# A change to a kernel

A Trainium2 kernel in raw Bass. Each change is traced through the code before it is run; then its result is given, and at the end why.

## The inputs

From the reference program:

~~~python
kernel_name = 'mk_xattn_ffn_d1_seqx_r8_ae4e09'
~~~

The reference program's inputs, by name, type and shape:

~~~text
x: float32 [8, 128, 128]
ctx_1024: float32 [8, 128, 128]
L0_xattn_wq: float32 [128, 128]
L0_xattn_bq: float32 [128]
L0_xattn_wk: float32 [128, 128]
L0_xattn_bk: float32 [128]
L0_xattn_wv: float32 [128, 128]
L0_xattn_bv: float32 [128]
L0_xattn_wo: float32 [128, 128]
L0_xattn_bo: float32 [128]
L0_ffn_norm_scale: float32 [128]
L0_ffn_gate_w: float32 [32, 128]
L0_ffn_gate_b: float32 [32]
L0_ffn_w1: float32 [32, 256, 128]
L0_ffn_b1: float32 [32, 256]
L0_ffn_w2: float32 [32, 128, 128]
L0_ffn_b2: float32 [32, 128]
~~~

## The kernel

This version passes the check below. Parts that the changes do not touch are left out, as marked.

~~~python
from contextlib import ExitStack
import numpy as np
import concourse.bass as bass
from concourse import mybir
F32 = mybir.dt.float32
BF16 = mybir.dt.bfloat16
I32 = mybir.dt.int32
U32 = mybir.dt.uint32
ALU = mybir.AluOpType
ACT = mybir.ActivationFunctionType
AX = mybir.AxisListType
P = 128
B = 8
D = 128
H = 16
DK = D // H
G = 4
HP = H // 2
E = 32
K = 4
FF = 128
TOK = B * P
C = 64
UNITS = 64
# ... lines 25 to 30 left out
PE_ROWS = (1, 3, 5, 7)
U = 4
ROW = D + 4
LIMIT = 7.0
ROUND = 3.0 * 2.0 ** 22
ALPHA = 1.702
EPS = 1e-5
# ... lines 38 to 46 stand in the diff
    c[:, C_TRI:C_TRI + P] = p[:, None] < p[None, :]
    c[:, C_IOTA:C_IOTA + E] = np.arange(E)
    c[:, C_BASE:C_BASE + E] = TOK * np.arange(E)
    b, k = np.meshgrid(np.arange(B), np.arange(K), indexing="ij")
    c[:, C_CODE:C_CODE + B * K] = (b * P * K + k).reshape(-1)[None, :] + K * p[:, None]
    c[:, C_P] = p
    c[:, C_DUMMY:C_DUMMY + TILES] = K * TOK + C * E + P * np.arange(TILES)[None, :] + p[:, None]
# ... lines 54 to 69 stand in the diff
    def sem(name):
        return ctx.enter_context(nc.semaphore(name))
    with ctx:
        routed = nc.dram_tensor("routed", (E * TOK, ROW), F32, kind="Internal").ap()
        returned = nc.dram_tensor("returned", (K * TOK + C * E + TILES * P, D), F32, kind="Internal").ap()
        x_sb = sb("x_sb", [P, B, D])
        xbo = sb("xbo", [P, B, D])
        cT_all = sb("cT_all", [P, B, P])
        yT_all = sb("yT_all", [P, B, P])
        wq_sb = sb("wq_sb", [P, D])
        wkv_sb = sb("wkv_sb", [P, 2 * D])
        wo_sb = sb("wo_sb", [P, D])
        bo_sb = sb("bo_sb", [P, D])
        sc_sb = sb("sc_sb", [P, D])
        gate_sb = sb("gate_sb", [P, E])
        gb_sb = sb("gb_sb", [P, E])
        g_sb = sb("g_sb", [P, E])
        cst = sb("cst", [P, C_END])
# ... lines 88 to 90 left out
        b_res = sb("b_res", [3 * E, 2, 2 * FF + D])
        b_part = sb("b_part", [3 * E, 3, 2 * FF + D], BF16)
# ... lines 93 to 101 stand in the diff
        st1 = sb("st1", [P, B, 6])
        mv1 = sb("mv1", [P, B, 2])
        ve1 = sb("ve1", [P, B])
        rs1 = sb("rs1", [P, B])
        half_neg = sb("half_neg", [P, B])
        y_all = sb("y_all", [P, B, D])
        kT_sb = sb("kT_sb", [P, B, P])
        qm = sb("qm", [P, B, GH, P])
# ... lines 110 to 117 stand in the diff
        on = sb("on", [P, D])
        onT = sb("onT", [P, P])
        x2 = sb("x2", [P, B, D])
        st2 = sb("st2", [P, 6])
        mv2 = sb("mv2", [P, 2])
        ve2 = sb("ve2", [P, 1])
        rs2 = sb("rs2", [P, 1])
# ... lines 125 to 127 left out
        ve3 = sb("ve3", [P, B])
        rs3 = sb("rs3", [P, B])
# ... lines 130 to 140 stand in the diff
        w_all = sb("w_all", [P, B, K])
# ... lines 142 to 150 stand in the diff
        nt = sb("nt", [UNITS, E])
        ones_e = sb("ones_e", [UNITS, E])
        incl = sb("incl", [UNITS, E])
        excl = sb("excl", [UNITS, E])
        past = sb("past", [UNITS, E])
# ... lines 156 to 176 left out
        dest_all = sb("dest_all", [P, TILES], U32)
        fin = w12_sb[:, :, :].rearrange("p e c -> p (e c)")[:, 0:B * K * D].rearrange("p (b k d) -> p b k d", b=B, k=K)
        acc = y_all
        y_slots = [pT[:, i // 2, 1, 2 * (i % 2):2 * (i % 2) + 2, :] for i in range(U)]
# ... lines 181 to 195 stand in the diff
        v_mm = sem("v_mm")
        qa_done = sem("qa_done")
# ... lines 198 to 203 stand in the diff
        wqkv_ld = sem("wqkv_ld")
        ln_ld = sem("ln_ld")
# ... lines 206 to 209 left out
        const_set = sem("const_set")
        pool_set = sem("pool_set")
# ... lines 212 to 217 left out
        xbo_done = sem("xbo_done")
# ... lines 219 to 224 left out
        v_done = sem("v_done")
# ... lines 226 to 232 left out
        o_mm = sem("o_mm")
        rden_done = sem("rden_done")
        on_done = sem("on_done")
        onT_mm = sem("onT_mm")
        onT_done = sem("onT_done")
        wo_mm = sem("wo_mm")
        x2_done = sem("x2_done")
        st2_done = sem("st2_done")
        mv2_done = sem("mv2_done")
        ve2_done = sem("ve2_done")
        rs2_done = sem("rs2_done")
        tmp_done = sem("tmp_done")
        code_set = sem("code_set")
        tT_mm = sem("tT_mm")
        tT_done = sem("tT_done")
        gate_mm = sem("gate_mm")
# ... lines 249 to 260 stand in the diff
        mv3_done = sem("mv3_done")
        ve3_done = sem("ve3_done")
# ... lines 263 to 265 left out
        wsub_done = sem("wsub_done")
        ew_done = sem("ew_done")
# ... lines 268 to 274 stand in the diff
        plan_mm = sem("plan_mm")
        tab_done = sem("tab_done")
# ... lines 277 to 311 left out
        def load_kept(engine, b):
            src = returned[0:K * TOK, :].rearrange("(b p k) d -> b p k d", k=K, p=P)
# ... lines 314 to 317 left out
        def weighted_sum(engine, bs):
            engine.wait_ge(w_done, 1)
            engine.wait_ge(xr_done, B)
            for k in range(K):
                for b in bs:
# ... lines 323 to 326 left out
                    engine.scalar_tensor_tensor(out=acc[:, b, :], in0=fin[:, b, k, :], scalar=w_all[:, b, k:k + 1],
                                                in1=acc[:, b, :] if k else xr[:, b, :],
                                                op0=ALU.mult, op1=ALU.add).then_inc(acc_done[b], 1)
        @block.sync
        def _(sp):
            x_rows = x.rearrange("(b p) d -> p b d", p=P)
            ctx_rows = ctxT.rearrange("i (b t) -> i b t", b=B)
            sp.dma_start(x_sb[:, 0:4, :], x_rows[:, 0:4]).then_inc(x_ld[0], 16)
            sp.dma_start(x_sb[:, 4:8, :], x_rows[:, 4:8]).then_inc(x_ld[1], 16)
            sp.dma_start(cst[:, :], consts).then_inc(cst_ld, 16)
# ... lines 337 to 343 stand in the diff
            sp.dma_start(b_sb[:, :], b12).then_inc(bias_ld, 16)
            sp.dma_start(routed.rearrange("(e r) c -> r e c", e=E)[0:C], blank).then_inc(filled, 16)
            sp.wait_ge(c_ld[1], 16)
            sp.wait_ge(yT_done, 2)
            for j in range(B):
                e0, e1 = j * E // B, (j + 1) * E // B
# ... lines 350 to 357 stand in the diff
                    if d == 0:
                        sp.wait_ge(tab_done, 3)
                    row_d = table(sp, mybir.EngineType.SP, 1, FIRST + 4 * d, 4, E * TOK - C)
# ... lines 361 to 365 left out
                if q >= U:
                    sp.wait_ge(xa_ld[q % U], 32 * (q // U))
                for h in range(2):
                    sp.dma_start(xt[0:C, 2 * q + h, :], routed[bass.ds(row_q[h], C), :]).then_inc(xa_ld[q % U], 16)
                if q % 2 == 1 and q < SINGLES - 1:
                    load_starts(sp, (q + 1) // 2)
                if d >= 0:
                    if d >= 2:
                        sp.wait_ge(xb_ld[d % 2], 32 * (d // 2))
                    for h in range(2):
                        sp.dma_start(xt[C:P, 2 * q + h, :], routed[bass.ds(row_d[2 + h], C), :]).then_inc(xb_ld[d % 2], 16)
            for i in range(U):
                sp.wait_ge(back[i], 32 * (PAIRS // U))
            for b in (0, 2, 4, 6):
                load_kept(sp, b)
            for b in (0, 2, 4, 6):
                store_out(sp, b)
            sp.wait_ge(out_st, 16 * B)
        @block.gpsimd
        def _(pool):
            pool.memset(half_neg[:, :], -0.5).then_inc(pool_set, 1)
# ... lines 387 to 393 stand in the diff
                pool.wait_ge(ve1_done, h + 1)
                pool.tensor_tensor(rs1[:, 4 * h:4 * h + 4], ve1[:, 4 * h:4 * h + 4], half_neg[:, 0:4],
# ... lines 396 to 407 stand in the diff
            pool.tensor_copy(b_part[:, 0, :], b_sb[:, :]).then_inc(bsplit, 1)
            pool.wait_ge(bsplit, 1)
            pool.tensor_tensor(b_res[:, 0, :], b_sb[:, :], b_part[:, 0, :], ALU.subtract).then_inc(bsplit, 1)
# ... lines 411 to 413 left out
            pool.tensor_tensor(b_res[:, 1, :], b_res[:, 0, :], b_part[:, 1, :], ALU.subtract).then_inc(bsplit, 1)
            pool.wait_ge(bsplit, 4)
            pool.tensor_copy(b_part[:, 2, :], b_res[:, 1, :]).then_inc(bsplit, 1)
            pool.wait_ge(bsplit, 5)
            pool.wait_ge(btab_set, 3)
# ... lines 419 to 449 stand in the diff
                pool.wait_ge(ysb_done, q + 1)
                pool.wait_ge(code_done, q + 1)
                pool.sem_inc(pool_turn, 1)
                for h in range(2):
                    pool.indirect_dma_start(
                        out=returned,
                        out_offset=bass.IndirectOffsetOnAxis(ap=dest_all[:, 2 * q + h:2 * q + h + 1], axis=0),
                        in_=y_slots[q % U][:, h, :], in_offset=None).then_inc(back[q % U], 16)
        @block.scalar
        def _(act):
            act.dma_start(bo_sb[:, :], bo.to_broadcast([P, D])).then_inc(ln_ld, 16)
            act.dma_start(sc_sb[:, :], scale.to_broadcast([P, D])).then_inc(ln_ld, 16)
            act.dma_start(gb_sb[:, :], gate_b.to_broadcast([P, E])).then_inc(ln_ld, 16)
            def copy(dst, src):
                return act.activation(dst, src, ACT.Copy)
            for h in range(2):
# ... lines 466 to 479 stand in the diff
                copy(v_ext[:, r % 2, :, 0:DK], v_ps.rearrange("p (h d) -> p h d", h=H)).then_inc(v_done, 1)
            def exp_half(half, r):
                act.wait_ge(st_mm[half], r + 1)
# ... lines 483 to 520 stand in the diff
                if q < PAIRS - 1:
                    act.wait_ge(xtT_mm, q + 2)
                    copy(xtT[:, 1 - par, :, :], bank[5 - par][:, 0:2 * P]).then_inc(xtT_done, 1)
                if 1 <= q < PAIRS + 1:
                    act.wait_ge(hidT_mm, q)
                    copy(hidT[:, 1 - par, :, :], bank[7 - par][:, 0:2 * P]).then_inc(hidT_done, 1)
                if q < PAIRS:
                    act.wait_ge(glu_done, q + 1)
                    act.activation(sg[:, par, :, :], glu[:, par, :, :], ACT.Sigmoid, scale=ALPHA).then_inc(sg_done, 1)
                if q >= 2:
# ... lines 531 to 533 left out
                    copy(y_slots[(q - 2) % U], bank[2 + par][:, 0:2 * D]).then_inc(ysb_done, 1)
# ... lines 535 to 539 left out
            def spread_weights(j):
                if j == 0:
                    act.wait_ge(w_done, 1)
                for m in (2 * j, 2 * j + 1):
                    r, k = m // K, m % K
                    act.activation(diag_w[:, r, k, :], ident, ACT.Copy,
                                   scale=w_all[:, PE_ROWS[r], k:k + 1]).then_inc(diag_w_done, 1)
# ... lines 547 to 560 left out
            for i, b in enumerate(PE_ROWS):
                act.wait_ge(weighed_mm, i + 1)
                copy(acc[:, b, :], bank[i][:, 0:D]).then_inc(acc_done[b], K)
                store_out(act, b)
        @block.tensor
        def _(pe):
            def busy(k, b=7):
                for _ in range(k):
                    pe.matmul(bank[b], ones_bf[:, :], ones_bf[:, None, :].to_broadcast([P, 4, P]), start=True, stop=True)
            pe.wait_ge(const_set, 1)
            busy(20)
            pe.wait_ge(cst_ld, 16)
            for b in range(B):
                if b % 4 == 0:
                    pe.wait_ge(y_done, b + 4)
# ... lines 576 to 592 stand in the diff
                return pe.matmul(bank[g][:, j * P:(j + 1) * P], qm[group(g), r, j, :], kT_sb[group(g), r, :],
                                 start=True, stop=True)
            def shift(g, j):
                pe.matmul(bank[g][:, j * P:(j + 1) * P], sel[group(g), j, :], mT_sb[group(g), :], start=True, stop=False)
# ... lines 597 to 599 left out
            def scores_block(half, row_plain, row_shifted):
                mine, other = (2 * half, 2 * half + 1), (2 - 2 * half, 3 - 2 * half)
                last = None
                for i in range(2 * GH):
                    if row_plain is not None and i < GH:
                        for g in mine:
                            last = plain(g, row_plain, i)
                        if i == GH - 1:
                            last.then_inc(s_mm[half], 1)
                    if row_shifted is not None:
# ... lines 610 to 614 left out
                        if i == 2 * GH - 1:
                            last.then_inc(st_mm[1 - half], 1)
            def weigh_values(half, par):
                for g in range(2):
                    for j in range(GH):
                        ins = pe.matmul(bank[7][32 * j:32 * j + 32, (2 * half + g) * P:(2 * half + g + 1) * P],
                                        v_ext[:, par, GH * (2 * half + g) + j, :], pT[:, half, g, j, :], start=True, stop=True)
                return ins
            def idle(s):
# ... lines 624 to 649 stand in the diff
                    pe.wait_ge(qb_done, 4)
                if 0 <= b < B:
                    pe.wait_ge(exp_done[0], b + 1)
# ... lines 653 to 724 stand in the diff
                if q >= SINGLES:
# ... lines 726 to 742 left out
            def pstep(q):
                par = q % 2
# ... lines 745 to 800 left out
        def _(dve):
            dve.memset(ones_bf[:, :], 1.0).then_inc(const_set, 1)
            dve.memset(ones_f[:, :], 1.0).then_inc(const_set, 1)
            for h in range(2):
                dve.wait_ge(x_ld[h], 16)
                for b in range(4 * h, 4 * h + 4):
                    dve.bn_stats(st1[:, b, :], x_sb[:, b, :]).then_inc(st1_done, 1)
                for b in range(4 * h, 4 * h + 4):
                    dve.wait_ge(st1_done, b + 1)
                    dve.bn_aggr(mv1[:, b, :], st1[:, b, :]).then_inc(mv1_done, 1)
                dve.wait_ge(mv1_done, 4 * h + 4)
                dve.tensor_scalar(ve1[:, 4 * h:4 * h + 4], mv1[:, 4 * h:4 * h + 4, 1], EPS, None,
                                  ALU.add).then_inc(ve1_done, 1)
            for b in range(B):
                dve.wait_ge(rs1_done, b // 4 + 1)
                dve.tensor_scalar(y_all[:, b, :], x_sb[:, b, :], mv1[:, b, 0:1], rs1[:, b:b + 1],
# ... lines 817 to 822 stand in the diff
            def take_q(h, src):
                dve.wait_ge(qb_mm, h + 1)
                for j in range(GH // 2, GH):
                    dve.tensor_scalar(qm[:, 4 * h:4 * h + 4, j, :], src.rearrange("p (b s) -> p b s", b=4),
# ... lines 827 to 904 stand in the diff
                              ALU.add).then_inc(plan_step, 1)
            dve.tensor_copy(cnt[:, :], bank[7][0:UNITS, 0:E]).then_inc(plan_step, 1)
            dve.wait_ge(plan_step, 2)
            dve.tensor_scalar(whole[:, :], share[:, :], ROUND, None, ALU.add).then_inc(plan_step, 1)
            dve.wait_ge(plan_step, 3)
            dve.tensor_scalar(nt[:, :], whole[:, :], -ROUND, 0.0, ALU.add, ALU.max).then_inc(plan_step, 1)
            dve.wait_ge(plan_step, 4)
            dve.tensor_tensor_scan(incl[:, :], ones_e[:, :], nt[:, :], 0.0, ALU.mult, ALU.add).then_inc(plan_step, 1)
            dve.wait_ge(plan_step, 5)
            dve.tensor_tensor(excl[:, :], incl[:, :], nt[:, :], ALU.subtract).then_inc(plan_step, 1)
            dve.tensor_scalar(past[:, :], incl[:, :], cst[0:UNITS, C_P:C_P + 1], None, ALU.is_le).then_inc(plan_step, 1)
            dve.wait_ge(plan_step, 7)
            dve.tensor_reduce(ecol[:, :], past[:, :], AX.X, ALU.add).then_inc(plan_step, 1)
# ... lines 918 to 982 left out
            def pstep(q):
                par = q % 2
# ... lines 985 to 1013 left out
def kernel(x, ctx_1024, L0_xattn_wq, L0_xattn_bq, L0_xattn_wk, L0_xattn_bk, L0_xattn_wv, L0_xattn_bv,
# ... lines 1015 to 1019 left out
    b1 = np.asarray(L0_ffn_b1).reshape(E, FF, 2).transpose(0, 2, 1).reshape(E, 2 * FF)
    b2 = np.asarray(L0_ffn_b2)
    arrays = {
        "x": np.asarray(x).reshape(TOK, D),
# ... lines 1024 to 1030 stand in the diff
        "w12T": np.concatenate([w1.transpose(3, 0, 2, 1).reshape(D, E, 2 * FF),
# ... lines 1032 to 1038 stand in the diff
    args = {k: nc.dram_tensor(f"in_{k}", v.shape, mybir.dt.from_np(v.dtype), kind="ExternalInput").ap()
            for k, v in arrays.items()}
    out = nc.dram_tensor("out_0", (TOK, D), F32, kind="ExternalOutput").ap()
    build(nc, out=out, **args)
    r = run_bass_kernel_spmd(nc, [{f"in_{k}": v for k, v in arrays.items()}], core_ids=[0])
    return r.results[0]["out_0"].reshape(B, P, D)
~~~

## The check

Each version is built for the chip and then run in the instruction-level simulator with its race detector on. The run must end, and the outputs must be finite and agree with the reference within bounds. A version can fail by a data race, a semaphore race, a deadlock, NaN or inf, wrong values, a read of memory that it has not written, or a refusal by the build. The simulator fills memory that was never written with NaN and refuses most reads of bytes that still belong to an earlier tile.

## Change 1, to the kernel above

~~~diff
--- before.py
+++ after.py
@@ -38,9 +38,10 @@
 C_ID, C_TRI, C_IOTA, C_BASE, C_CODE, C_P, C_DUMMY = 0, 128, 256, 288, 320, 352, 353
 C_PAIR = C_DUMMY + TILES
 C_NEXT, C_HALF, C_PART, C_MASK = C_PAIR + 1, C_PAIR + 2, C_PAIR + 3, C_PAIR + 4
-C_BQ, C_BK, C_END = C_MASK + 4, C_MASK + 8, C_MASK + 9
+C_BQ, C_BK, C_BV, C_END = C_MASK + 4, C_MASK + 8, C_MASK + 9, C_MASK + 10
 GH = H // G
-def shape_constants(bq, bk):
+SLOTS = 3
+def shape_constants(bq, bk, bv):
     c = np.zeros((P, C_END), np.float32)
     p = np.arange(P)
     c[:, C_ID:C_ID + P] = np.eye(P)
@@ -54,16 +55,17 @@
     c[:, C_NEXT] = p + 1
     c[:, C_HALF] = p % C
     c[:, C_PART] = np.where(p < 3 * E, p % E, -1)
-    c[:, C_PAIR] = p % 32
+    c[:, C_PAIR] = p % 32 // 2
     c[:, C_MASK:C_MASK + GH] = p[:, None] // DK % GH == np.arange(GH)[None, :]
     c[p, C_BQ + p // DK % GH] = bq
     c[:, C_BK] = bk
+    c[:, C_BV] = bv
     return c
 def blank_rows():
     r = np.zeros((C, E, ROW), np.float32)
     r[:, :, D] = K * TOK + C * np.arange(E)[None, :] + np.arange(C)[:, None]
     return r
-def build(nc, x, ctxT, wqT, wkvT, bv, woT, bo, scale, gateT, gate_b, w12T, b12, blank, consts, out):
+def build(nc, x, ctxT, wqT, wkvT, woT, bo, scale, gateT, gate_b, w12T, b12, blank, consts, out):
     ctx = ExitStack()
     def sb(name, shape, dt=F32):
         return ctx.enter_context(nc.sbuf_tensor(name, shape, dt))
@@ -93,9 +95,11 @@
         bias_tab = sb("bias_tab", [P, 2 * FF + D], BF16)
         oh_first = sb("oh_first", [P, E], BF16)
         oh_unit = sb("oh_unit", [P, UNITS], BF16)
-        bv_row = sb("bv_row", [1, D])
         tri_bf = sb("tri_bf", [P, P], BF16)
-        sel = sb("sel", [P, GH, P])
+        sel = sb("sel", [P, GH, P], BF16)
+        id_bf = sb("id_bf", [P, P], BF16)
+        less_base = sb("less_base", [P, E], BF16)
+        bo_full = sb("bo_full", [P, D])
         ones_bf = sb("ones_bf", [P, P], BF16)
         ones_f = sb("ones_f", [P, P])
         ident = cst[:, C_ID:C_ID + P]
@@ -110,8 +114,10 @@
         diag_w = qm[:, 0:len(PE_ROWS), :, :]
         v_ext = sb("v_ext", [P, 2, H, 32])
         table_ahead = sb("table_ahead", [P, 1])
-        mx = sb("mx", [P, G, 32])
-        mT_sb = sb("mT_sb", [P, P])
+        mx = sb("mx", [P, G, 32], BF16)
+        mx_words = mx[:, :, :].bitcast(F32)
+        mx_parts = mx[:, :, :].rearrange("p g (c two) -> p g c two", two=2)
+        mT_sb = sb("mT_sb", [P, P], BF16)
         pT = sb("pT", [P, 2, 2, HP // 2, P])
         oT = sb("oT", [P, G, P])
         rden = sb("rden", [P, H, 1])
@@ -130,11 +136,10 @@
         a3 = sb("a3", [P, B])
         c3 = sb("c3", [P, B])
         tmp = sb("tmp", [P, D])
-        rows = sb("rows", [P, 2, K, ROW])
+        rows = sb("rows", [P, SLOTS, K, ROW])
         tT = sb("tT", [P, P])
-        top = sb("top", [P, 8])
+        top = sb("top", [P, B, 8])
         topi = sb("topi", [P, 8], U32)
-        top_all = sb("top_all", [P, B, K])
         ew = sb("ew", [P, B, K])
         sw = sb("sw", [P, B])
         rsw = sb("rsw", [P, B])
@@ -142,9 +147,8 @@
         hot = sb("hot", [P, K, E])
         m_bf = sb("m_bf", [P, E], BF16)
         m_sum = sb("m_sum", [P, E], BF16)
-        place = sb("place", [P, E])
         pl_hot = sb("pl_hot", [P, K, E])
-        pos = sb("pos", [P, 2, K], U32)
+        pos = sb("pos", [P, SLOTS, K], U32)
         cnt = sb("cnt", [UNITS, E])
         share = sb("share", [UNITS, E])
         whole = sb("whole", [UNITS, E])
@@ -181,15 +185,15 @@
         scores = [ctx.enter_context(nc.psum_tensor(f"scores{i}", [P, 1024], F32)) for i in range(2)]
         bank = [scores[0][:, 0:512], scores[0][:, 512:1024], scores[1][:, 0:512], scores[1][:, 512:1024]]
         bank += [ctx.enter_context(nc.psum_tensor(f"bank{i}", [P, 512], F32))[:, :] for i in range(4, 8)]
-        mT_ps = bank[6][:, 0:P]
-        v_ps = bank[6][:, P:P + D]
-        onT_ps = bank[5][:, 0:P]
+        mT_ps = [bank[4][:, 0:P], bank[6][:, 0:P]]
+        v_ps = bank[7][:, 0:D]
+        onT_ps = bank[6][:, P:2 * P]
         wo_ps = bank[5][:, P:P + D]
         tT_ps = bank[5][:, 2 * P:3 * P]
         g_ps = bank[5][:, 3 * P:3 * P + E]
-        rank_ps = bank[7][:, 0:E]
+        rank_ps = bank[6][:, 2 * P:2 * P + E]
+        bo_ps = bank[6][:, 3 * P:4 * P]
         cst_ld = sem("cst_ld")
-        bv_ld = sem("bv_ld")
         qa_mm = sem("qa_mm")
         qb_mm = sem("qb_mm")
         kT_mm = sem("kT_mm")
@@ -198,6 +202,9 @@
         qb_done = sem("qb_done")
         kT_done = sem("kT_done")
         max_done = [sem("max_done0"), sem("max_done1")]
+        split_done = [sem("split_done0"), sem("split_done1")]
+        bo_mm = sem("bo_mm")
+        bo_done = sem("bo_done")
         mT_mm = [sem("mT_mm0"), sem("mT_mm1")]
         mT_done = [sem("mT_done0"), sem("mT_done1")]
         rows_done = sem("rows_done")
@@ -249,12 +256,10 @@
         g_done = sem("g_done")
         top_done = sem("top_done")
         topi_done = sem("topi_done")
-        keep_done = sem("keep_done")
         hot_done = sem("hot_done")
         m_done = sem("m_done")
         rank_mm = sem("rank_mm")
         msum_done = sem("msum_done")
-        place_done = sem("place_done")
         plhot_done = sem("plhot_done")
         pos_done = sem("pos_done")
         st3_done = sem("st3_done")
@@ -268,7 +273,7 @@
         sw_done = sem("sw_done")
         rsw_done = sem("rsw_done")
         w_done = sem("w_done")
-        sent = [sem("sent0"), sem("sent1")]
+        sent = [sem(f"sent{i}") for i in range(SLOTS)]
         cnt_mm = sem("cnt_mm")
         plan_step = sem("plan_step")
         diag_done = sem("diag_done")
@@ -337,7 +342,6 @@
             sp.dma_start(cT_all[:, 0:4, :], ctx_rows[:, 0:4]).then_inc(c_ld[0], 16)
             sp.dma_start(wkv_sb[:, :], wkvT).then_inc(wqkv_ld, 16)
             sp.dma_start(wq_sb[:, :], wqT).then_inc(wqkv_ld, 16)
-            sp.dma_start(bv_row[:, :], bv).then_inc(bv_ld, 16)
             sp.dma_start(cT_all[:, 4:8, :], ctx_rows[:, 4:8]).then_inc(c_ld[1], 16)
             sp.dma_start(wo_sb[:, :], woT).then_inc(wo_ld, 16)
             sp.dma_start(gate_sb[:, :], gateT).then_inc(wo_ld, 16)
@@ -350,8 +354,8 @@
                 sp.dma_start(w12_sb[:, e0:e1, :], w12T[:, e0:e1, :]).then_inc(ffw_ld, 16)
             sp.wait_ge(tab_done, 1)
             row_a = table(sp, mybir.EngineType.SP, 1, 0, 4, E * TOK - C)
-            for par in range(2):
-                sp.wait_ge(sent[par], 16 * K * (B // 2))
+            for i in range(SLOTS):
+                sp.wait_ge(sent[i], 16 * K * len(range(i, B, SLOTS)))
             for q in range(PAIRS):
                 d = q - SINGLES
                 if d >= 0:
@@ -387,7 +391,6 @@
             pool.memset(v_ext[:, :, :, :], 0.0).then_inc(pool_set, 1)
             pool.memset(mx[:, :, :], 0.0).then_inc(pool_set, 1)
             pool.memset(rows[:, :, :, :], 0.0).then_inc(pool_set, 1)
-            pool.memset(m_sum[:, :], 0.0).then_inc(msum_done, 1)
             pool.wait_ge(pool_set, 4)
             pool.memset(v_ext[:, :, :, DK:DK + 1], 1.0).then_inc(pool_set, 1)
             for h in range(2):
@@ -396,12 +399,14 @@
                                    ALU.pow).then_inc(rs1_done, 1)
             pool.wait_ge(x_ld[0], 16)
             pool.wait_ge(x_ld[1], 16)
-            pool.wait_ge(ln_ld, 48)
-            pool.tensor_tensor(xbo[:, :, :], x_sb[:, :, :], bo_sb[:, None, :].to_broadcast([P, B, D]),
+            pool.wait_ge(cst_ld, 16)
+            pool.tensor_scalar(m_sum[:, :], cst[:, C_BASE:C_BASE + E], 1.0 / P, None, ALU.mult).then_inc(msum_done, 1)
+            pool.tensor_scalar(less_base[:, :], cst[:, C_BASE:C_BASE + E], -1.0 / P, None, ALU.mult).then_inc(msum_done, 1)
+            pool.wait_ge(bo_done, 1)
+            pool.tensor_tensor(xbo[:, :, :], x_sb[:, :, :], bo_full[:, None, :].to_broadcast([P, B, D]),
                                ALU.add).then_inc(xbo_done, 1)
             pool.memset(bias_tab[:, :], 0.0).then_inc(btab_set, 1)
             pool.memset(aside[:, :], 0.0).then_inc(btab_set, 1)
-            pool.wait_ge(cst_ld, 16)
             pool.tensor_scalar(oh_first[:, :], cst[:, C_IOTA:C_IOTA + E], cst[:, C_PART:C_PART + 1], None,
                                ALU.is_equal).then_inc(btab_set, 1)
             pool.wait_ge(bias_ld, 16)
@@ -419,31 +424,34 @@
             for j in range(3):
                 pool.tensor_copy(bias_tab[E * j:E * (j + 1), :], b_part[E * j:E * (j + 1), j, :]).then_inc(btab_set, 1)
                 pool.wait_ge(btab_set, 4 + j)
-            def scatter(r, ks):
-                for k in ks:
+            def scatter(r):
+                for k in range(K):
                     pool.indirect_dma_start(
-                        out=routed, out_offset=bass.IndirectOffsetOnAxis(ap=pos[:, r % 2, k:k + 1], axis=0),
-                        in_=rows[:, r % 2, k, :], in_offset=None).then_inc(sent[r % 2], 16)
-            for s in range(B + 2):
-                c, d = s - 2, s - 1
-                if c >= 0:
-                    if c >= 2:
-                        pool.wait_ge(sent[c % 2], 16 * K * (c // 2))
+                        out=routed, out_offset=bass.IndirectOffsetOnAxis(ap=pos[:, r % SLOTS, k:k + 1], axis=0),
+                        in_=rows[:, r % SLOTS, k, :], in_offset=None).then_inc(sent[r % SLOTS], 16)
+            for s in range(B + 3):
+                c, e = s - 2, s - 3
+                if 0 <= c < B:
+                    pool.wait_ge(mv2_done, c + 1)
+                    if c >= 1:
+                        pool.wait_ge(rows_done, c)
+                        pool.wait_ge(g_done, c)
+                    pool.tensor_scalar(ve2[:, :], mv2[:, 1:2], 1.0 + EPS, EPS * EPS, ALU.mult, ALU.add).then_inc(ve2_done, 1)
+                    pool.wait_ge(ve2_done, c + 1)
+                    pool.tensor_tensor(rs2[:, :], ve2[:, :], half_neg[:, 0:1], ALU.pow).then_inc(rs2_done, 1)
+                if e >= 0:
+                    if e >= SLOTS:
+                        pool.wait_ge(sent[e % SLOTS], 16 * K * (e // SLOTS))
                     pool.sem_inc(pool_turn, 1)
-                    pool.tensor_copy(rows[:, c % 2, :, D], cst[:, C_CODE + K * c:C_CODE + K * (c + 1)]).then_inc(code_set, 1)
-                    pool.wait_ge(rank_mm, c + 1)
+                    pool.tensor_copy(rows[:, e % SLOTS, :, D], cst[:, C_CODE + K * e:C_CODE + K * (e + 1)]).then_inc(code_set, 1)
+                    pool.wait_ge(rank_mm, e + 1)
                     pool.tensor_tensor(m_sum[:, :], m_sum[:, :], m_bf[:, :], ALU.add).then_inc(msum_done, 1)
-                    pool.wait_ge(code_set, c + 1)
-                    pool.wait_ge(rows_done, c + 1)
-                    pool.wait_ge(pos_done, c + 1)
+                    pool.wait_ge(code_set, e + 1)
+                    pool.wait_ge(rows_done, e + 1)
+                    pool.wait_ge(pos_done, e + 1)
                     pool.wait_ge(filled, 16)
                     pool.sem_inc(pool_turn, 1)
-                    scatter(c, (0,))
-                if 0 <= d < B:
-                    pool.wait_ge(ve2_done, d + 1)
-                    pool.tensor_tensor(rs2[:, :], ve2[:, :], half_neg[:, 0:1], ALU.pow).then_inc(rs2_done, 1)
-                if c >= 0:
-                    scatter(c, (1, 2, 3))
+                    scatter(e)
             pool.wait_ge(ve3_done, 1)
             pool.tensor_tensor(rs3[:, :], ve3[:, :], half_neg[:, :], ALU.pow).then_inc(rs3_done, 1)
             for q in range(PAIRS):
@@ -466,14 +474,13 @@
                 act.wait_ge(yT_mm, h + 1)
                 copy(yT_all[:, 4 * h:4 * h + 4, :], bank[h]).then_inc(yT_done, 1)
             def take_q(h, src):
-                act.wait_ge(qa_mm, h + 1)
                 for j in range(GH // 2):
                     act.activation(qm[:, 4 * h:4 * h + 4, j, :], src.rearrange("p (b s) -> p b s", b=4), ACT.Identity,
                                    bias=cst[:, C_BQ + j:C_BQ + j + 1],
                                    scale=cst[:, C_MASK + j:C_MASK + j + 1]).then_inc(qa_done, 1)
-            def take_k(h):
+            def take_k(h, src):
                 act.wait_ge(kT_mm, h + 1)
-                act.activation(kT_sb[:, 4 * h:4 * h + 4, :], bank[4].rearrange("p (b s) -> p b s", b=4), ACT.Identity,
+                act.activation(kT_sb[:, 4 * h:4 * h + 4, :], src.rearrange("p (b s) -> p b s", b=4), ACT.Identity,
                                bias=cst[:, C_BK:C_BK + 1]).then_inc(kT_done, 1)
             def take_v(r):
                 act.wait_ge(v_mm, r + 1)
@@ -483,38 +490,52 @@
                 act.activation(pT[:, half, :, :, :], scores[half][:, :].rearrange("p (j i s) -> p j i s", j=2, i=HP // 2),
                                ACT.Exp, scale=float(DK) ** -0.5).then_inc(exp_done[half], 1)
             act.wait_ge(cst_ld, 16)
-            take_k(0)
+            take_k(0, bank[4])
+            act.wait_ge(qa_mm, 1)
             take_q(0, bank[2])
             act.wait_ge(pool_set, 5)
             take_v(0)
-            for s in range(B + 2):
+            for s in range(B + 3):
                 a, b, c = s, s - 1, s - 2
+                if 0 <= c < B:
+                    act.wait_ge(onT_mm, c + 1)
+                    copy(onT[:, :], onT_ps).then_inc(onT_done, 1)
                 if 0 <= b < B:
                     exp_half(1, b)
                 if s == 0:
-                    take_k(1)
-                if c >= 0:
-                    act.wait_ge(tT_mm, c + 1)
-                    copy(tT[:, :], tT_ps).then_inc(tT_done, 1)
+                    take_k(1, bank[5])
+                if a < B:
+                    act.wait_ge(mT_mm[0], a + 1)
+                    copy(mT_sb[0:64, :], mT_ps[0][0:64, :]).then_inc(mT_done[0], 1)
                 if 0 <= b < B:
                     act.wait_ge(pv_mm, b + 1)
                     copy(oT[:, :, :], bank[7]).then_inc(oT_done, 1)
+                if s == 1:
+                    act.wait_ge(qb_done, 4)
+                    take_q(1, bank[5])
+                if 0 <= c < B:
+                    act.wait_ge(tmp_done, c + 1)
+                    copy(x2[:, c, :], wo_ps).then_inc(x2_done, 1)
+                    if c >= SLOTS:
+                        act.wait_ge(sent[c % SLOTS], 16 * K * (c // SLOTS))
+                    act.wait_ge(rs2_done, c + 1)
+                    act.activation(rows[:, c % SLOTS, :, 0:D], tmp[:, None, :].to_broadcast([P, K, D]), ACT.Copy,
+                                   scale=rs2[:, 0:1]).then_inc(rows_done, 1)
                 if a < B:
                     exp_half(0, a)
+                if 0 <= c < B:
+                    act.wait_ge(tT_mm, c + 1)
+                    copy(tT[:, :], tT_ps).then_inc(tT_done, 1)
+                if a < B:
                     act.wait_ge(mT_mm[1], a + 1)
-                    copy(mT_sb[64:128, :], mT_ps[64:128, :]).then_inc(mT_done[1], 1)
+                    copy(mT_sb[64:128, :], mT_ps[1][64:128, :]).then_inc(mT_done[1], 1)
                 if a < B - 1:
                     take_v(a + 1)
-                if s == 0:
-                    take_q(1, bank[5])
-                if 0 <= b < B:
-                    act.wait_ge(onT_mm, b + 1)
-                    copy(onT[:, :], onT_ps).then_inc(onT_done, 1)
             act.wait_ge(wsub_done, 1)
             act.activation(ew[:, :, :], ew[:, :, :], ACT.Exp).then_inc(ew_done, 1)
             act.activation(table_ahead[:, :], half_neg[:, 0:1], ACT.Sigmoid)
-            for par in range(2):
-                act.wait_ge(sent[par], 16 * K * (B // 2))
+            for i in range(SLOTS):
+                act.wait_ge(sent[i], 16 * K * len(range(i, B, SLOTS)))
             load_starts(act, 0)
             def pstep(q):
                 par = q % 2
@@ -576,17 +597,12 @@
                 ins = pe.transpose(bank[b // 4][:, (b % 4) * P:(b % 4 + 1) * P], y_all[:, b, :], ident)
                 if b % 4 == 3:
                     ins.then_inc(yT_mm, 1)
-            def project_k(h):
-                pe.matmul(bank[4], wkv_sb[:, 0:D], cT_all[:, 4 * h:4 * h + 4, :], start=True, stop=True).then_inc(kT_mm, 1)
+            def project_k(h, dst):
+                pe.matmul(dst, wkv_sb[:, 0:D], cT_all[:, 4 * h:4 * h + 4, :], start=True, stop=True).then_inc(kT_mm, 1)
             def project_q(h, dst):
                 return pe.matmul(dst, wq_sb[:, :], yT_all[:, 4 * h:4 * h + 4, :], start=True, stop=True)
-            def project_half(h, qa, qb):
-                project_k(h)
-                project_q(h, qa).then_inc(qa_mm, 1)
-                project_q(h, qb).then_inc(qb_mm, 1)
             def project_v(r):
-                pe.matmul(v_ps, ones_f[0:1, :], bv_row[0:1, :], start=True, stop=False)
-                pe.matmul(v_ps, cT_all[:, r, :], wkv_sb[:, D:2 * D], start=False, stop=True).then_inc(v_mm, 1)
+                pe.matmul(v_ps, cT_all[:, r, :], wkv_sb[:, D:2 * D], start=True, stop=True).then_inc(v_mm, 1)
             def group(g):
                 return slice(32 * g, 32 * g + 32)
             def plain(g, r, j):
@@ -624,26 +640,28 @@
                 if s >= B:
                     busy(2, 0)
             def turn_max(half, r):
-                pe.wait_ge(max_done[half], r + 1)
-                pe.matmul(mT_ps[64 * half:64 * half + 64, :], mx[:, 2 * half:2 * half + 2, :], ident,
+                pe.wait_ge(split_done[half], r + 1)
+                pe.matmul(mT_ps[half][64 * half:64 * half + 64, :], mx[:, 2 * half:2 * half + 2, :], id_bf[:, :],
                           start=True, stop=True).then_inc(mT_mm[half], 1)
             pe.wait_ge(wqkv_ld, 32)
             pe.wait_ge(c_ld[0], 16)
             pe.wait_ge(yT_done, 1)
-            project_half(0, bank[2], bank[3])
-            pe.wait_ge(bv_ld, 16)
-            pe.wait_ge(const_set, 2)
+            project_k(0, bank[4])
+            project_q(0, bank[2]).then_inc(qa_mm, 1)
+            project_q(0, bank[3]).then_inc(qb_mm, 1)
             project_v(0)
             pe.wait_ge(yT_done, 2)
             pe.wait_ge(c_ld[1], 16)
             pe.wait_ge(wo_ld, 32)
-            busy(4)
-            for s in range(B + 2):
-                a, b, c = s, s - 1, s - 2
+            pe.matmul(bo_ps, cst[:, C_BV:C_BV + 1].to_broadcast([P, P]), wo_sb[:, :], start=True, stop=True).then_inc(bo_mm, 1)
+            busy(4, 0)
+            for s in range(B + 3):
+                a, b, c, e = s, s - 1, s - 2, s - 3
                 if s == 0:
                     pe.wait_ge(kT_done, 1)
                     pe.wait_ge(qa_done, 2)
                     pe.wait_ge(qb_done, 2)
+                    pe.wait_ge(const_set, 5)
                 if s == 4:
                     pe.wait_ge(kT_done, 2)
                     pe.wait_ge(qa_done, 4)
@@ -653,72 +671,72 @@
                     pe.wait_ge(mT_done[1], b + 1)
                 scores_block(0, a if a < B else None, b if 0 <= b < B else None)
                 if s == 0:
-                    project_k(1)
-                    pe.wait_ge(const_set, 5)
+                    project_k(1, bank[5])
+                if 0 <= c < B:
+                    if c == 0:
+                        pe.wait_ge(bo_done, 1)
+                    pe.wait_ge(on_done, c + 1)
+                    pe.transpose(onT_ps, on[:, :], ident).then_inc(onT_mm, 1)
+                idle(s)
                 if 0 <= b < B:
                     if b >= 1:
                         pe.wait_ge(oT_done, b)
-                    if b >= 2:
-                        pe.wait_ge(place_done, b - 1)
-                    if b == 0:
-                        pe.wait_ge(qb_done, 4)
-                    pe.wait_ge(v_done, b + 1)
+                    pe.wait_ge(v_done, min(b + 2, B))
                     weigh_values(0, b % 2)
+                if 0 <= c < B:
+                    if c == 0:
+                        pe.wait_ge(xbo_done, 1)
+                        pe.wait_ge(qa_done, 4)
+                    else:
+                        pe.wait_ge(g_done, c)
+                    pe.matmul(wo_ps, ident, xbo[:, c, :], start=True, stop=False)
+                    pe.wait_ge(onT_done, c + 1)
+                    pe.matmul(wo_ps, onT[:, :], wo_sb[:, :], start=False, stop=True).then_inc(wo_mm, 1)
                 idle(s)
-                if c >= 0:
-                    pe.wait_ge(tmp_done, c + 1)
-                    pe.transpose(tT_ps, tmp[:, :], ident).then_inc(tT_mm, 1)
                 if a < B:
-                    pe.wait_ge(v_done, a + 1)
                     turn_max(0, a)
-                idle(s)
-                if c >= 0:
-                    pe.wait_ge(tT_done, c + 1)
-                    pe.matmul(g_ps, tT[:, :], gate_sb[:, :], start=True, stop=True).then_inc(gate_mm, 1)
                 if 0 <= b < B:
                     pe.wait_ge(exp_done[1], b + 1)
                     weigh_values(1, b % 2).then_inc(pv_mm, 1)
+                if e >= 0:
+                    pe.wait_ge(m_done, e + 1)
+                    pe.wait_ge(msum_done, e + 2)
+                    pe.matmul(rank_ps, tri_bf[:, :], m_bf[:, :], start=True, stop=False)
+                    pe.matmul(rank_ps, ones_bf[:, :], m_sum[:, :], start=False, stop=True).then_inc(rank_mm, 1)
+                idle(s)
                 if a < B:
                     pe.wait_ge(mT_done[0], a + 1)
                     scores_block(1, a, a)
-                idle(s)
+                if s == 0:
+                    pe.wait_ge(kT_done, 2)
+                    project_q(1, bank[5]).then_inc(qb_mm, 1)
                 if 0 <= b < B:
                     pe.wait_ge(oT_done, b + 1)
-                    if b == 0:
-                        pe.wait_ge(kT_done, 2)
                     for g in range(G):
                         ins = pe.transpose(bank[4][:, g * P:(g + 1) * P], oT[:, g, :], ident)
                     ins.then_inc(o_mm, 1)
+                if a < B - 1:
+                    project_v(a + 1)
                 idle(s)
-                if c >= 0:
-                    pe.wait_ge(m_done, c + 1)
-                    pe.wait_ge(msum_done, c + 1)
-                    pe.matmul(rank_ps, tri_bf[:, :], m_bf[:, :], start=True, stop=False)
-                    pe.matmul(rank_ps, ones_bf[:, :], m_sum[:, :], start=False, stop=True).then_inc(rank_mm, 1)
-                if a < B - 1:
-                    pe.wait_ge(mT_done[0], a + 1)
-                    if s == 0:
-                        project_q(1, bank[5]).then_inc(qa_mm, 1)
-                    project_v(a + 1)
+                if 0 <= c < B:
+                    pe.wait_ge(tmp_done, c + 1)
+                    pe.wait_ge(x2_done, c + 1)
+                    pe.transpose(tT_ps, tmp[:, :], ident).then_inc(tT_mm, 1)
                 if a < B:
+                    if e >= 0:
+                        pe.wait_ge(plhot_done, e + 1)
                     turn_max(1, a)
-                if s == 0:
-                    project_q(1, bank[7]).then_inc(qb_mm, 1)
-                if 0 <= b < B:
-                    idle(s)
-                    pe.wait_ge(on_done, b + 1)
-                    if b == 0:
-                        pe.wait_ge(qa_done, 4)
-                    pe.transpose(onT_ps, on[:, :], ident).then_inc(onT_mm, 1)
-                    idle(s)
-                    pe.wait_ge(onT_done, b + 1)
-                    pe.matmul(wo_ps, onT[:, :], wo_sb[:, :], start=True, stop=True).then_inc(wo_mm, 1)
-            pe.wait_ge(msum_done, B + 1)
-            pe.wait_ge(place_done, B)
-            pe.matmul(bank[7][0:UNITS, 0:E], ones_bf[:, 0:UNITS], m_sum[:, :], start=True, stop=True).then_inc(cnt_mm, 1)
+                idle(s)
+                if 0 <= c < B:
+                    pe.wait_ge(tT_done, c + 1)
+                    pe.matmul(g_ps, tT[:, :], gate_sb[:, :], start=True, stop=True).then_inc(gate_mm, 1)
+            pe.wait_ge(msum_done, B + 2)
+            pe.matmul(bank[7][0:UNITS, 0:E], ones_bf[:, 0:UNITS], m_sum[:, :], start=True, stop=False)
+            pe.matmul(bank[7][0:UNITS, 0:E], ones_bf[:, 0:UNITS], less_base[:, :], start=False, stop=True).then_inc(cnt_mm, 1)
             pe.wait_ge(plan_step, 2)
             busy(9)
             pe.wait_ge(diag_done, 1)
+            pe.wait_ge(plhot_done, B)
             pe.matmul(bank[6][:, 0:4 * UNITS], ones_f[0:UNITS, :], diag[:, :, :], start=True, stop=True).then_inc(plan_mm, 1)
             def turn_rows(q):
                 pe.wait_ge(xa_ld[q % U], 32 * (q // U + 1))
@@ -817,6 +835,7 @@
                                   ALU.subtract, ALU.mult).then_inc(y_done, 1)
             dve.wait_ge(cst_ld, 16)
             dve.tensor_copy(tri_bf[:, :], cst[:, C_TRI:C_TRI + P]).then_inc(const_set, 1)
+            dve.tensor_copy(id_bf[:, :], ident).then_inc(const_set, 1)
             dve.tensor_scalar(sel[:, :, :], cst[:, C_IOTA:C_IOTA + GH, None].to_broadcast([P, GH, P]),
                               cst[:, C_PAIR:C_PAIR + 1], -1.0, ALU.is_equal, ALU.mult).then_inc(const_set, 1)
             dve.memset(ones_e[:, :], 1.0).then_inc(const_set, 1)
@@ -827,78 +846,79 @@
                                       cst[:, C_MASK + j:C_MASK + j + 1], cst[:, C_BQ + j:C_BQ + j + 1],
                                       ALU.mult, ALU.add).then_inc(qb_done, 1)
             def row_max(half, r):
+                mine = slice(2 * half, 2 * half + 2)
                 dve.wait_ge(s_mm[half], r + 1)
-                dve.tensor_reduce(mx[:, 2 * half:2 * half + 2, 0:GH],
-                                  scores[half][:, :].rearrange("p (g j t) -> p g j t", g=2, j=GH),
+                if r >= 1:
+                    dve.wait_ge(mT_mm[half], r)
+                dve.tensor_reduce(mx_words[:, mine, 0:GH], scores[half][:, :].rearrange("p (g j t) -> p g j t", g=2, j=GH),
                                   AX.X, ALU.max).then_inc(max_done[half], 1)
+                dve.wait_ge(max_done[half], r + 1)
+                dve.tensor_tensor(mx_parts[:, mine, 0:GH, 0], mx_words[:, mine, 0:GH], mx_parts[:, mine, 0:GH, 1],
+                                  ALU.subtract).then_inc(split_done[half], 1)
             take_q(0, bank[3])
-            dve.wait_ge(pool_set, 5)
-            dve.wait_ge(xbo_done, 1)
+            dve.wait_ge(bo_mm, 1)
             dve.wait_ge(ln_ld, 48)
-            for s in range(B + 2):
-                a, b, c = s, s - 1, s - 2
+            dve.tensor_tensor(bo_full[:, :], bo_ps, bo_sb[:, :], ALU.add).then_inc(bo_done, 1)
+            dve.wait_ge(pool_set, 4)
+            for s in range(B + 3):
+                a, b, c, e = s, s - 1, s - 2, s - 3
                 if a < B:
                     row_max(0, a)
-                    dve.wait_ge(mT_mm[0], a + 1)
-                    dve.tensor_copy(mT_sb[0:64, :], mT_ps[0:64, :]).then_inc(mT_done[0], 1)
-                if c >= 0:
+                if e >= 0:
+                    dve.wait_ge(hot_done, e + 1)
+                    dve.wait_ge(msum_done, e + 2)
+                    with nc.allow_low_precision(reason="sums of at most four zeros and ones are exact"):
+                        dve.tensor_reduce(m_bf[:, :], hot[:, :, :].rearrange("p k e -> p e k"), AX.X,
+                                          ALU.add).then_inc(m_done, 1)
+                if 0 <= c < B:
+                    dve.wait_ge(wo_mm, c + 1)
+                    dve.bn_stats(st2[:, :], wo_ps).then_inc(st2_done, 1)
+                    dve.wait_ge(st2_done, c + 1)
+                    if c >= 1:
+                        dve.wait_ge(ve2_done, c)
+                    dve.bn_aggr(mv2[:, :], st2[:, :]).then_inc(mv2_done, 1)
+                    dve.wait_ge(mv2_done, c + 1)
+                    if c >= 1:
+                        dve.wait_ge(tT_mm, c)
+                        dve.wait_ge(rows_done, c)
+                    dve.scalar_tensor_tensor(out=tmp[:, :], in0=wo_ps, scalar=mv2[:, 0:1],
+                                             in1=sc_sb[:, :], op0=ALU.subtract, op1=ALU.mult).then_inc(tmp_done, 1)
+                if e >= 0:
+                    dve.wait_ge(rank_mm, e + 1)
+                    dve.tensor_tensor(pl_hot[:, :, :], hot[:, :, :], rank_ps[:, None, :].to_broadcast([P, K, E]),
+                                      ALU.mult).then_inc(plhot_done, 1)
+                    dve.wait_ge(plhot_done, e + 1)
+                    if e >= SLOTS:
+                        dve.wait_ge(sent[e % SLOTS], 16 * K * (e // SLOTS))
+                    with nc.allow_low_precision(reason="row numbers below 2**15 are exact"):
+                        dve.tensor_reduce(pos[:, e % SLOTS, :], pl_hot[:, :, :], AX.X, ALU.add).then_inc(pos_done, 1)
+                if a < B:
+                    row_max(1, a)
+                if s == 0:
+                    take_q(1, bank[5])
+                if 0 <= b < B:
+                    o16 = bank[4].rearrange("p (h d) -> p h d", h=H)
+                    dve.wait_ge(o_mm, b + 1)
+                    dve.reciprocal(rden[:, :, :], o16[:, :, DK:DK + 1]).then_inc(rden_done, 1)
+                    dve.wait_ge(rden_done, b + 1)
+                    if b >= 1:
+                        dve.wait_ge(onT_mm, b)
+                    dve.tensor_tensor(on[:, :].rearrange("p (h d) -> p h d", h=H), o16[:, :, 0:DK],
+                                      rden[:, :, :].to_broadcast([P, H, DK]), ALU.mult).then_inc(on_done, 1)
+                if 0 <= c < B:
                     dve.wait_ge(gate_mm, c + 1)
                     dve.wait_ge(rs2_done, c + 1)
                     dve.scalar_tensor_tensor(out=g_sb[:, :], in0=g_ps, scalar=rs2[:, 0:1], in1=gb_sb[:, :],
                                              op0=ALU.mult, op1=ALU.add).then_inc(g_done, 1)
                     dve.wait_ge(g_done, c + 1)
                     dve.sem_inc(dve_turn, 1)
-                    dve.max(top[:, :], g_sb[:, :]).then_inc(top_done, 1)
+                    dve.max(top[:, c, :], g_sb[:, :]).then_inc(top_done, 1)
                     dve.wait_ge(top_done, c + 1)
-                    dve.max_index(topi[:, :], top[:, :], g_sb[:, :]).then_inc(topi_done, 1)
-                    dve.tensor_copy(top_all[:, c, :], top[:, 0:K]).then_inc(keep_done, 1)
+                    dve.max_index(topi[:, :], top[:, c, :], g_sb[:, :]).then_inc(topi_done, 1)
                     dve.wait_ge(topi_done, c + 1)
                     dve.tensor_tensor(hot[:, :, :], cst[:, None, C_IOTA:C_IOTA + E].to_broadcast([P, K, E]),
                                       topi[:, 0:K, None].to_broadcast([P, K, E]), ALU.is_equal).then_inc(hot_done, 1)
-                    dve.wait_ge(hot_done, c + 1)
-                    dve.wait_ge(msum_done, c + 1)
-                    with nc.allow_low_precision(reason="sums of at most four zeros and ones are exact"):
-                        dve.tensor_reduce(m_bf[:, :], hot[:, :, :].rearrange("p k e -> p e k"), AX.X,
-                                          ALU.add).then_inc(m_done, 1)
-                if a < B:
-                    row_max(1, a)
-                if s == 0:
-                    take_q(1, bank[7])
-                if 0 <= b < B:
-                    o16 = bank[4].rearrange("p (h d) -> p h d", h=H)
-                    dve.wait_ge(o_mm, b + 1)
-                    dve.reciprocal(rden[:, :, :], o16[:, :, DK:DK + 1]).then_inc(rden_done, 1)
-                    dve.wait_ge(rden_done, b + 1)
-                    dve.tensor_tensor(on[:, :].rearrange("p (h d) -> p h d", h=H), o16[:, :, 0:DK],
-                                      rden[:, :, :].to_broadcast([P, H, DK]), ALU.mult).then_inc(on_done, 1)
-                if c >= 0:
-                    if c >= 2:
-                        dve.wait_ge(sent[c % 2], 16 * K * (c // 2))
-                    dve.tensor_scalar(rows[:, c % 2, :, 0:D], tmp[:, None, :].to_broadcast([P, K, D]), rs2[:, 0:1], None,
-                                      ALU.mult).then_inc(rows_done, 1)
-                    dve.wait_ge(rank_mm, c + 1)
-                    dve.tensor_tensor(place[:, :], rank_ps, cst[:, C_BASE:C_BASE + E], ALU.add).then_inc(place_done, 1)
-                    dve.wait_ge(place_done, c + 1)
-                    dve.tensor_tensor(pl_hot[:, :, :], hot[:, :, :], place[:, None, :].to_broadcast([P, K, E]),
-                                      ALU.mult).then_inc(plhot_done, 1)
-                    dve.wait_ge(plhot_done, c + 1)
-                    with nc.allow_low_precision(reason="row numbers below 2**15 are exact"):
-                        dve.tensor_reduce(pos[:, c % 2, :], pl_hot[:, :, :], AX.X, ALU.add).then_inc(pos_done, 1)
-                if 0 <= b < B:
-                    dve.wait_ge(wo_mm, b + 1)
-                    dve.tensor_tensor(x2[:, b, :], wo_ps, xbo[:, b, :], ALU.add).then_inc(x2_done, 1)
-                    dve.wait_ge(x2_done, b + 1)
-                    dve.bn_stats(st2[:, :], x2[:, b, :]).then_inc(st2_done, 1)
-                    dve.wait_ge(st2_done, b + 1)
-                    dve.bn_aggr(mv2[:, :], st2[:, :]).then_inc(mv2_done, 1)
-                    dve.wait_ge(mv2_done, b + 1)
-                    dve.tensor_scalar(ve2[:, :], mv2[:, 1:2], 1.0 + EPS, EPS * EPS, ALU.mult, ALU.add).then_inc(ve2_done, 1)
-                    if c >= 0:
-                        dve.wait_ge(rows_done, c + 1)
-                    dve.scalar_tensor_tensor(out=tmp[:, :], in0=x2[:, b, :], scalar=mv2[:, 0:1],
-                                             in1=sc_sb[:, :], op0=ALU.subtract, op1=ALU.mult).then_inc(tmp_done, 1)
-            dve.wait_ge(keep_done, B)
-            dve.tensor_tensor(ew[:, :, :], top_all[:, :, :], top_all[:, :, 0:1].to_broadcast([P, B, K]),
+            dve.tensor_tensor(ew[:, :, :], top[:, :, 0:K], top[:, :, 0:1].to_broadcast([P, B, K]),
                               ALU.subtract).then_inc(wsub_done, 1)
             dve.wait_ge(cnt_mm, 1)
             dve.tensor_scalar(share[:, :], bank[7][0:UNITS, 0:E], 1.0 / C, 0.5 / C - 0.5 - 1.0 / C, ALU.mult,
@@ -1024,7 +1044,6 @@
         "ctxT": np.asarray(ctx_1024).reshape(TOK, D).T,
         "wqT": np.asarray(L0_xattn_wq).T,
         "wkvT": np.concatenate([np.asarray(L0_xattn_wk).T, np.asarray(L0_xattn_wv).T], axis=1),
-        "bv": np.asarray(L0_xattn_bv).reshape(1, D),
         "woT": np.asarray(L0_xattn_wo).T, "bo": np.asarray(L0_xattn_bo).reshape(1, D),
         "scale": np.asarray(L0_ffn_norm_scale).reshape(1, D),
         "gateT": np.asarray(L0_ffn_gate_w).T, "gate_b": np.asarray(L0_ffn_gate_b).reshape(1, E),
@@ -1032,7 +1051,7 @@
                                 np.asarray(L0_ffn_w2).transpose(2, 0, 1)], axis=2),
         "b12": np.tile(np.concatenate([b1, b2], axis=1), (3, 1)),
         "blank": blank_rows(),
-        "consts": shape_constants(np.asarray(L0_xattn_bq), np.asarray(L0_xattn_bk)),
+        "consts": shape_constants(np.asarray(L0_xattn_bq), np.asarray(L0_xattn_bk), np.asarray(L0_xattn_bv)),
     }
     arrays = {k: np.ascontiguousarray(v) for k, v in arrays.items()}
     nc = bacc.Bacc("TRN2", target_bir_lowering=False, num_devices=1)
~~~

### Trace

1. Hunks in order.
- Constants: `C_BV` column added, `C_END` +1, `C_PAIR` becomes `p % 32 // 2`, `SLOTS = 3`; input `bv` dropped.
- SBUF: `bv_row`, `top_all`, `place` removed; `id_bf`, `less_base`, `bo_full` added; `sel`, `mx`, `mT_sb` become BF16 with views `mx_words` and `mx_parts`; `rows` and `pos` get three slots; `top` is per row.
- PSUM: `mT_ps[0]` in bank 4, `mT_ps[1]`, `onT_ps`, `rank_ps`, `bo_ps` in bank 6, `v_ps` in bank 7.
- Semaphores: `split_done`, `bo_mm`, `bo_done`, three `sent`; `bv_ld`, `keep_done`, `place_done` gone.
- SP: final `sent` waits. Pool: `m_sum` preset, `xbo` from `bo_full`, `ve2` moved here, scatter at `s - 3`.
- ACT: takes `mT_ps[0]`, `x2`, `rows`. PE and DVE loops are reordered to `B + 3` steps. Host: array list.

2. Max split. `mx_words` is [P, 4, 16] fp32. `row_max` writes words 0..3, then writes word minus high half into the low half. Does the in-place write spoil its input? Each output element lies inside the word read at the same index, so nothing later is destroyed. The remaining columns are zero by the pool memset, which `pool_set` 4 covers. The two halves sit at rows 2j and 2j+1 of the group after `turn_max`, and `sel` with `p % 32 // 2` picks both with -1. Rows 8..31 have pair index 4 or more, so they give zero. `sel`/`mT_sb` and `mx`/`id_bf` are both-BF16 pairs. Residual rounding only moves the softmax shift, which cancels against the ones column.

3. `const_set`: ones_bf 1, ones_f 2, tri 3, id 4, sel 5, ones_e 6. PE waits 5 before the first use of `id_bf` and `sel`, so the inserted increment does not starve them. `ones_f` is no longer needed by `project_v`.

4. Bias of v. Normalised weights sum to one, so bv passes through as bv·woT. `bo_ps` multiplies the broadcast `C_BV` column with `wo_sb`, after `wo_ld` 32 and `cst_ld`. DVE adds `bo_sb` (one PSUM input) after `ln_ld` 48. Pool's `bo_done` wait needs only preamble work, and `rs1` was already produced before it: no cycle. The first later writer of bank 6 is `turn_max(1, 0)`, behind `split_done[1]`, which follows the DVE read.

5. Counts in BF16. `m_sum` starts at 1024e/128 = 8e, at most 248, plus at most 8 hits: 256, still exact. The rank sum over 128 partitions gives 1024e plus rank. `less_base` takes off 1024e for the count. `msum_done`: 2 after setup, e+3 after each add. PE for e=0 waits 2, e=7 waits 9, the end waits 10 = 2 + 8. DVE's overwrite of `m_bf` waits e+2, so add e-1 has read it; that add waited `rank_mm` e.

6. Bank 7. At s=0 `project_v(1)` overwrites `v_ps`; the old `v_done` wait is gone. PE has waited `mT_done[0]` 1 and `kT_done` 2, both by ACT instructions queued after `take_v(0)`; the ScalarE queue is strict FIFO per the Trainium skill's PSUM page. At s=1 `weigh_values` waits `v_done` 2; at s=8, min(9, 8) = 8. `project_v` at s≥1 follows `oT_done` b+1. `take_v(a+1)` reuses the parity of b, yet `v_mm` comes after both `weigh_values` of b.

7. Bank 4: `turn_max(0, a)` at s≥2 could collide with DVE reading the o transposes of s-1. The onT transpose earlier in the step waited `on_done` c+1, the same row. The o transposes wait for the ACT copy through `mT_done[0]`.

8. Bank 6, s=5: onT (row 3) comes after `mT_done[1]` 5; rank (e=2) comes after `onT_done` 4; `turn_max(1, 5)` waits `plhot_done` 3. Every reader is finished before the next writer, as the page's bank-by-quadrant guard asks. The final plan matmul waits `plhot_done` 8.

9. Bank 5. s=0: k, then `kT_done` 2, then q. DVE reads, then ACT after `qb_done` 4, and PE's wo at s=2 waits `qa_done` 4. Each row: xbo and wo form one group with no other bank 5 matmul between them, so its bits survive. DVE reads, `tmp_done`, ACT copies x2, PE waits `x2_done`, then tT, `tT_done`, gate, `g_done`, next wo. The last g read is before `diag_done`.

10. Single buffers. `mv2`: `ve2_done` c. `tmp`: `tT_mm` c and `rows_done` c. `rs2`: pool waits `rows_done` c and `g_done` c. `on`: DVE waits `onT_mm` b. `onT`, `tT`, `oT` and `mT_sb` rewrites follow a later PE instruction than the last reader. `x2` now comes from ACT; `x2_done` 8 reaches DVE through PE and `gate_mm` 8.

11. Three slots. c=3 on ACT waits `sent[0]` 64 at s=5; scatter 0 was issued in pool's s=3. c=6 waits 128. Scatter of c needs `rows_done` c+1, so no newer increments can meet these waits. Pool's code column and DVE's `pos` wait the same values. Final values: 64·3, 64·3, 64·2, matching rows 0,3,6 / 1,4,7 / 2,5.

12. Is there a cycle in step s? ACT waits `onT_mm` first; PE reaches it using only work of earlier steps or the preamble, chiefly `exp_done[0]`, `mT_done[1]` and `on_done` of s-1. DVE waits `wo_mm`; PE before it needs onT, `oT_done` b and `v_done`, all free of this step's `mv2`. ACT's rows wait `rs2_done`, from pool on `mv2_done`, given by DVE before it waits `rank_mm`. Rank needs `m_done`, issued before wo. Then scores 1, o, project_v, tT, turn 1, gate match ACT's exp 0, tT, mT 1, v. At s=1 `qb_done` 4 comes from DVE's s=0. Steps 8 to 10 drop the guarded parts on all engines alike. `idle` at s=8 writes bank 0 after `exp_done[0]` 8.

13. Operands: ACT Copy with pointer scale and broadcast input, pool arithmetic on SBUF only, one PSUM input per DVE operation. SBUF growth is below 1 KiB; the total cannot be formed. Some later readers are in left-out lines.

14. Nothing found fails. The riskiest new access is `rank_ps` sharing bank 6 with the turned maxima, closed by `pe.wait_ge(plhot_done, e + 1)`. Residual doubt lies in the builder's view of the bitcast and the unseen tail. The forecast is a pass.

Verdict before the run: it passes the check (chance of passing: 83 in 100).

### Result

The version passed the check. It also gave the right result on a Trainium2 chip.

## Why change 1 passed

A near version failed with a data race:

~~~text
PsumBankConflict: PSUM bank conflict (core 0): Activation READ(bank5) and the earlier DVE READ(bank5) both use PSUM bank 5, partitions 0-31, and nothing orders them: the earlier instruction is DVE instruction #52 and engine Activation is only synchronized with DVE instructions through #49.
[cut]
~~~

From that version to this one:

~~~diff
--- before.py
+++ after.py
@@ -515,9 +515,8 @@
                     take_q(1, bank[5])
                 if 0 <= c < B:
-                    act.wait_ge(wo_mm, c + 1)
+                    act.wait_ge(tmp_done, c + 1)
                     copy(x2[:, c, :], wo_ps).then_inc(x2_done, 1)
                     if c >= SLOTS:
                         act.wait_ge(sent[c % SLOTS], 16 * K * (c // SLOTS))
-                    act.wait_ge(tmp_done, c + 1)
                     act.wait_ge(rs2_done, c + 1)
                     act.activation(rows[:, c % SLOTS, :, 0:D], tmp[:, None, :].to_broadcast([P, K, D]), ACT.Copy,
~~~

`wo_ps` in bank 5 now has readers on two engines. DVE reads it in `dve.bn_stats(st2[:, :], wo_ps)` and again in the `scalar_tensor_tensor` that writes `tmp`; ScalarE reads it in `copy(x2[:, c, :], wo_ps)`. With only `wo_mm` to wait for, the ScalarE copy could run as soon as the matmul finished, beside either DVE read.

The line that keeps them apart is `act.wait_ge(tmp_done, c + 1)` in front of the copy. `tmp_done` is raised by the later DVE read, and that instruction stands behind `st2_done` and `mv2_done`, so both DVE reads have finished. On the other side, `pe.wait_ge(x2_done, c + 1)` holds the transpose into `tT_ps`, same bank, until the copy has finished.

The near version waited only `wo_mm` before the copy and took `tmp_done` after it. Its message reports an Activation read of bank 5 against an earlier DVE read, DVE instruction #52, with Activation synchronized only through #49. The only line that moved is the `tmp_done` wait, from behind the x2 copy to in front of it, so the pair is the x2 copy and one of the two DVE reads of `wo_ps`.

The deciding rule is in the message and in the Trainium skill's PSUM page: two engines on one bank and quadrant must be ordered, reads against reads included. The page measured error 1004 and mostly wrong data for such reads on trn2. The near version on a chip: not run.

The trace in hindsight. The forecast was right. Step 9 decided it with "DVE reads, `tmp_done`, ACT copies x2, PE waits `x2_done`", the very order the near version lacked. Step 14 ranked bank 6 as the riskiest access; the near version's run shows that bank 5 was the place that broke. The pass, in the simulator and on the chip, settles the doubts of step 14 about the bitcast and the unseen tail for this version. Step 9's closing remark that the last `g_ps` read precedes `diag_done` rested on left-out lines.

To carry over. When a change gives a PSUM result a reader on a second engine, check that the two engines' reads of one bank and quadrant are ordered, this reader waiting for the other engine's last read or the other engine's reads waiting for this one, and not that both wait only for the matmul, and that the next matmul into that bank and quadrant waits for the final reader.
